# A change to a kernel

A Trainium2 kernel in Tile. Each change is traced through the code before it is run; then its result is given, and at the end why.

## The inputs

The reference program's inputs, by name, type and shape:

~~~text
x: float32 [32, 128, 128]
ctx_1024: float32 [32, 128, 128]
mask_1x1xSxS2_if1: int32 [1, 1, 128, 128]
L0_attn_w_qkv: float32 [384, 128]
L0_attn_w_out: float32 [128, 128]
L0_xattn_Wq: float32 [128, 128]
L0_xattn_bq: float32 [128]
L0_xattn_Wk: float32 [128, 128]
L0_xattn_bk: float32 [128]
L0_xattn_Wv: float32 [128, 128]
L0_xattn_bv: float32 [128]
L0_xattn_Wo: float32 [128, 128]
L0_xattn_bo: float32 [128]
L0_ffn_Wq: float32 [128, 128]
L0_ffn_Wk: float32 [128, 128]
L0_ffn_Wv: float32 [128, 128]
L0_ffn_Wo: float32 [128, 128]
L0_ffn_Wff: float32 [128, 128]
L1_attn_w_qkv: float32 [128, 384]
L1_xattn_Wq: float32 [128, 128]
L1_xattn_bq: float32 [128]
L1_xattn_Wk: float32 [128, 128]
L1_xattn_bk: float32 [128]
L1_xattn_Wv: float32 [128, 128]
L1_xattn_bv: float32 [128]
L1_xattn_Wo: float32 [128, 128]
L1_xattn_bo: float32 [128]
L1_ffn_W_up: float32 [64, 1024]
L1_ffn_A_up: float32 [64, 64, 32]
L1_ffn_B_up: float32 [64, 64, 32]
L1_ffn_scale_up: float32 [1]
L1_ffn_bias_up: float32 [4096]
L1_ffn_W_down: float32 [64, 4096]
L1_ffn_A_down: float32 [64, 32, 64]
L1_ffn_B_down: float32 [64, 32, 64]
L1_ffn_scale_down: float32 [1]
L1_ffn_bias_down: float32 [1024]
L2_attn_w_in: float32 [384, 128]
L2_attn_b_in: float32 [384]
L2_attn_conv_w: float32 [384, 3]
L2_attn_conv_b: float32 [384]
L2_attn_w1: float32 [64, 33]
L2_attn_b1: float32 [64]
L2_attn_w2: float32 [256, 64]
L2_attn_b2: float32 [256]
L2_attn_filt_bias: float32 [2, 128]
L2_attn_filt_decay: float32 [2, 128]
L2_attn_w_out: float32 [128, 128]
L2_attn_b_out: float32 [128]
L2_xattn_W_q: float32 [128, 128]
L2_xattn_b_q: float32 [128]
L2_xattn_W_k: float32 [128, 128]
L2_xattn_b_k: float32 [128]
L2_xattn_W_v: float32 [128, 128]
L2_xattn_b_v: float32 [128]
L2_xattn_W_out: float32 [128, 128]
L2_xattn_b_out: float32 [128]
L2_ffn_W1: float32 [512, 128]
L2_ffn_b1: float32 [512]
L2_ffn_W2: float32 [128, 512]
L2_ffn_b2: float32 [128]
L2_ffn_scale: float32 []
L3_attn_Wq: float32 [128, 1024]
L3_attn_Wk: float32 [128, 1024]
L3_attn_Wv: float32 [128, 1024]
L3_attn_W_pre_th: float32 [16, 16]
L3_attn_W_post_th: float32 [16, 16]
L3_attn_mem_k: float32 [16, 4, 64]
L3_attn_mem_v: float32 [16, 4, 64]
L3_attn_head_scale_params: float32 [1, 16, 1, 1]
L3_attn_Wg: float32 [128, 1024]
L3_attn_bg: float32 [1024]
L3_attn_Wo: float32 [1024, 128]
L3_xattn_wq: float32 [128, 128]
L3_xattn_bq: float32 [128]
L3_xattn_wk: float32 [128, 128]
L3_xattn_bk: float32 [128]
L3_xattn_wv: float32 [128, 128]
L3_xattn_bv: float32 [128]
L3_ffn_Wqkv: float32 [6, 128, 3072]
L3_ffn_q_scale: float32 [6, 64]
L3_ffn_k_scale: float32 [6, 64]
L3_ffn_Wo: float32 [6, 1024, 128]
L3_ffn_ln_g: float32 [6, 128]
L3_ffn_ln_b: float32 [6, 128]
L3_ffn_W1: float32 [6, 128, 682]
L3_ffn_b1: float32 [6, 682]
L3_ffn_W2: float32 [6, 341, 128]
L3_ffn_b2: float32 [6, 128]
~~~

## The kernel

This version passes the check below. Parts that the changes do not touch are left out, as marked.

~~~python
import math
from contextlib import ExitStack
import ml_dtypes
import numpy as np
import concourse.bacc as bacc
import concourse.bass as bass
import concourse.tile as tile
from concourse import mybir
from concourse.bass_utils import run_bass_kernel_spmd
from concourse.masks import make_identity
F32 = mybir.dt.float32
BF16 = mybir.dt.bfloat16
# ... lines 13 to 20 left out
S = 128
# ... lines 22 to 92 left out
def _constants():
# ... lines 94 to 123 left out
    band = np.where((k > q) | (q > k + 32), f(-1.0e30), f(0.0))
    c["half"] = np.concatenate([np.tile(causal, (1, 4)), np.tile(band, (1, 4))], axis=1).astype(bf)
    a, ib, j = (p % 8)[:, None, None], np.arange(16)[None, :, None], np.arange(132)[None, None, :]
    c["mem"] = np.where(8 * ib + a < j - 4, f(FMASK), f(0.0)).reshape(128, 16 * 132)
    hide = np.full((128, 1360), -1.0e30, f)
    for ib in range(16):
        w = 32 * (ib // 4) + 36
        at = (0, 144, 416, 832)[ib // 4] + (ib % 4) * w
        hide[:, at:at + w] = np.where((8 * ib + p % 8)[:, None] < np.arange(w)[None] - 4, f(-1.0e30), f(0.0))
# ... lines 133 to 152 left out
    base = ((half + f(0.4 * 64)) / f(1.4 * 64)).astype(f)
    power = (t - 64) / f(16)
    sc = np.power(base[None, :], power[:, None]).astype(f)
    sc = np.concatenate([sc, sc], -1)
    sgn = np.where(np.arange(64) < 32, f(-1), f(1))
    cos, sin = np.cos(fr).astype(f), (np.sin(fr) * sgn).astype(f)
    c["rot"] = np.stack([np.stack([cos * sc, sin * sc], 1), np.stack([cos / sc, sin / sc], 1)], 1).astype(f)
# ... lines 160 to 167 left out
def _layout(i):
    mats, cols, rows = _mats(i), _cols(i), _rows(i)
    a = {
        "x": i["x"], "ctx": i["ctx_1024"],
        "mask": np.asarray(i["mask_1x1xSxS2_if1"]).reshape(128, 128),
        "mats": np.stack(list(mats.values()), axis=1),
        "cols": np.stack(list(cols.values()), axis=1),
        "rows": np.stack(list(rows.values()))[None],
# ... lines 176 to 222 left out
class General:
    def __init__(self, ctx, tc, i, out, names):
# ... lines 225 to 230 left out
        cp = self.cp = ctx.enter_context(tc.tile_pool(name="const", bufs=1))
        self.X = cp.tile([128, NB, 128], F32, name="X")
        self.load_x()
        def load(key, dt=F32, eng=None):
            src = i[key]
            t = cp.tile(list(src.shape), dt, name=key)
# ... lines 237 to 243 left out
        self.ident = cp.tile([128, 128], F32, name="ident")
        make_identity(nc, self.ident)
        self.identh = cp.tile([128, 2, 128], BF16, name="identh")
        nc.vector.tensor_copy(self.identh[:, 0, :], self.ident)
        nc.vector.tensor_scalar(self.identh[:, 1, :], self.ident, 80.0, None, ALU.mult)
        self.ones = cp.tile([1, 128], F32, name="ones")
        nc.vector.memset(self.ones, 1.0)
        self.eps = cp.tile([128, 1], F32, name="eps")
        nc.vector.memset(self.eps, EPS)
        self.mv = cp.tile([128, NB, 2], F32, name="mv")
        self.rstd = cp.tile([128, NB], F32, name="rstd")
# ... lines 255 to 299 left out
    def mm(self, out, lhsT, rhs, start=True, stop=True):
        self.nc.tensor.matmul(out, lhsT=lhsT, rhs=rhs, start=start, stop=stop)
# ... lines 302 to 337 left out
    def mha(self, pre, cross, scale, causal=False, mask=None, out=True):
        nc, tc = self.nc, self.tc
        ob = f"{pre}_bo" in self.row_at
        with ExitStack() as es:
# ... lines 342 to 354 left out
            for b4 in range(NB // 4):
# ... lines 356 to 385 left out
                for j in range(4):
# ... lines 387 to 389 left out
                    for hf in range(2):
                        sc = self.p2([128, 2, 512], "sc")
                        for u in range(2):
                            g = 32 * (2 * hf + u)
                            self.mm(sc[:, u, :], qT[g:g + 32, c], kTm[g:g + 32, j], stop=not causal)
                            if causal:
                                self.mm(sc[:, u, :], self.identh[:, 1, :], self.half[:, 0:512], start=False)
                        s8 = sc.rearrange("p u (r k) -> p (u r) k", r=4)
# ... lines 398 to 443 left out
    def l0_ffn(self):
        nc, tc = self.nc, self.tc
        scale = 128.0 ** -0.5
        with ExitStack() as es:
# ... lines 448 to 452 left out
            for b4 in range(NB // 4):
# ... lines 454 to 471 left out
                for j in range(4):
                    b = 4 * b4 + j
                    c = slice(128 * j, 128 * j + 128)
                    P = wk.tile([128, 16, 128], F32, tag="P", name="P")
                    for hf in range(2):
                        sc = self.p2([128, 2, 512], "sc")
                        for u in range(2):
                            g = 32 * (2 * hf + u)
                            self.mm(sc[:, u, :], kT[g:g + 32, c], qTm[g:g + 32, j])
                        s8 = sc.rearrange("p u (r k) -> p (u r) k", r=4)
                        mx = wk.tile([128, 8], F32, tag="mx", name="mx")
                        nc.vector.tensor_reduce(mx, s8, AX.X, ALU.max)
                        t = P[:, 8 * hf:8 * hf + 8, :]
# ... lines 485 to 487 left out
                    nc.vector.tensor_reduce(rs, P, AX.X, ALU.add)
# ... lines 489 to 492 left out
                    for h in range(16):
                        self.mm(av[:, h, :], P[:, h, :], vs[:, h, :])
# ... lines 495 to 935 left out
    def l3_attn_one(self, b, wk, w2, dr, raw, rn, x, aw, awo, abg, hide, mv, mix1, mix2, kT):
# ... lines 937 to 991 left out
        nc.vector.tensor_tensor(kept, kept, thr[:, :, 7:8].to_broadcast([128, 9, J]), ALU.is_ge)
# ... lines 993 to 1114 left out
    def band_one(self, b, wk, Z, x, raw, rn, va, wqkv, wo):
# ... lines 1116 to 1118 left out
        qkT = wk.tile([128, 16, 128], F32, tag="qkT", name="qkT")
        for u in range(4):
# ... lines 1121 to 1124 left out
            (nc.vector.tensor_copy if u % 2 else nc.scalar.copy)(qkT[:, 4 * u:4 * u + 4, :], p)
# ... lines 1126 to 1130 left out
        for f in range(2):
            sc = self.p2([128, 2, 4, 128], "sc")
            for e in range(2):
                self.mm(sc[:, e].rearrange("p c k -> p (c k)"), self.identh[:, 0, :], self.half[:, 512:1024],
                        stop=False)
            for c in range(4):
                for e in range(2):
                    r = slice(64 * e, 64 * e + 64)
                    self.mm(sc[:, e, c, :], qkT[r, 4 * f + c, :], qkT[r, 8 + 4 * f + c, :], start=False,
                            stop=c == 3)
            s8 = sc.rearrange("p e c k -> p (e c) k")
# ... lines 1142 to 1161 left out
        H = wk.tile([128, NB, 64], F32, tag="H", name="H", bufs=1)
        for b4 in range(NB // 4):
            p = self.p1([128, 4, 64])
            self.mm(p, self.bg("shift"), Z[:, 4 * b4:4 * b4 + 4, 64:128])
            nc.scalar.copy(H[:, 4 * b4:4 * b4 + 4, :], p)
            for j in range(4):
                b = 4 * b4 + j
                st = self.sp.tile([128, 2, 6], F32, tag="bnst2", name="bnst2")
                nc.vector.bn_stats(st[:, 0, :], Z[:, b, 0:64])
                nc.vector.bn_stats(st[:, 1, :], H[:, b, :])
                nc.vector.bn_aggr(self.mv[:, b, :], st)
        self.rstds()
        for b4 in range(NB // 4):
            xn = wk.tile([128, 4, 128], F32, tag="xn", name="xn")
            for j in range(4):
                b = 4 * b4 + j
                for src, o in ((Z[:, b, 0:64], 0), (H[:, b, :], 64)):
                    nc.vector.tensor_scalar(xn[:, j, o:o + 64], src, self.mv[:, b, 0:1], self.rstd[:, b:b + 1],
                                            ALU.subtract, ALU.mult)
            p = self.p1([128, 512])
            for j in range(4):
                nc.tensor.transpose(p[:, 128 * j:128 * j + 128], xn[:, j, :], self.ident)
            xT = wk.tile([128, 512], F32, tag="xT", name="xT")
            nc.scalar.activation(xT, p, AF.Identity, bias=self.col(f"L3f_b{l}"), scale=self.col(f"L3f_g{l}"))
            us = []
            for c in range(3):
                m = min(128, 341 - 128 * c)
                gp = self.p1([128, 512], "gp")
                self.mm(gp[0:m], w1[:, 341 + 128 * c:341 + 128 * c + m], xT)
                g = wk.tile([128, 512], F32, tag="g", name="g")
                nc.scalar.activation(g[0:m], gp[0:m], AF.Gelu, bias=self.col(f"L3f_b1{l}1{c}")[0:m])
                ap = self.p1([128, 512], "ap")
                self.mm(ap[0:m], w1[:, 128 * c:128 * c + m], xT)
                u = wk.tile([128, 512], F32, tag=f"u{c}", name=f"u{c}")
                nc.vector.scalar_tensor_tensor(u[0:m], ap[0:m], self.col(f"L3f_b1{l}0{c}")[0:m], g[0:m],
                                               ALU.add, ALU.mult)
                us.append((u, m))
            y = self.p1([128, 4, 128], "y")
            for j in range(4):
                for c, (u, m) in enumerate(us):
                    self.mm(y[:, j, :], u[0:m, 128 * j:128 * j + 128], w2[0:m, c, :], start=c == 0, stop=False)
                self.mm(y[:, j, :], self.ones, self.row(f"L3f_b2{l}"), start=False)
            z = Z[:, 4 * b4:4 * b4 + 4, :]
            nc.vector.tensor_tensor(z, z, y, ALU.add)
            if l == DEPTH - 1:
                x = self.X[:, 4 * b4:4 * b4 + 4, :]
                nc.gpsimd.tensor_tensor(x, x, z, ALU.add)
class Lane:
    def __init__(self, engine, tc):
        self.engine, self.tc, self.last = engine, tc, None
    def __getattr__(self, name):
        call = getattr(self.engine, name)
        def run(*a, **k):
            if name == "dma_start":
                return call(*a, **k)
            with self.tc.issue_after(self.last.ins) if self.last is not None else ExitStack():
                self.last = call(*a, **k)
            return self.last
        return run
class Ordered:
    def __init__(self, nc, tc):
        self.nc = nc
        for e in ("tensor", "vector", "scalar", "gpsimd"):
            setattr(self, e, Lane(getattr(nc, e), tc))
    def __getattr__(self, name):
        return getattr(self.nc, name)
class Fast(General):
    LOW, HIGH = 1.0e-20, 1.0e25
    general = False
    def __init__(self, *a):
        super().__init__(*a)
# ... lines 1233 to 1244 stand in the diff
            m = self.mat_at
            cuts = (0, m["L2a_in0"], m["L3x_q"], len(m))
            with self.tc.tile_pool(name="ctxT", bufs=1) as cx:
                self.some_mats(cx, *cuts[0:2])
                self.ctxT = cx.tile([128, NB * 128], F32, name="ctxT")
                with self.tc.tile_pool(name="small0", bufs=4) as self.sp:
                    self.stream((("L0a", "causal"), ("L0x", "cross"), ("L0f", "keys"), ("L1a", "plain"), ("L1x", "masked")),
                                context=True, fresh=True)
            dr = es0.enter_context(self.tc.tile_pool(name="L2ad", bufs=1, space=DRAM))
            self.flt = dr.tile([2, 128, 256], F32, name="flt")
            self.filters()
            with self.tc.tile_pool(name="small3", bufs=4) as self.sp:
                self.l1_ffn()
            with self.tc.tile_pool(name="ctxT1", bufs=1) as cx:
                self.some_mats(cx, *cuts[1:3])
                with self.tc.tile_pool(name="small5", bufs=4) as self.sp:
                    self.l2_attn()
                self.ctxT = cx.tile([128, NB * 128], F32, name="ctxT")
                with self.tc.tile_pool(name="small1", bufs=4) as self.sp:
                    self.stream((("L2x", "cross"),), context=True)
                with self.tc.tile_pool(name="small4", bufs=4) as self.sp:
                    self.l2_ffn()
            with ExitStack() as es:
                self.pools(es, "c")
                self.l3_attn()
            with self.tc.tile_pool(name="small2", bufs=4) as self.sp:
                self.l3_ffn()
    def look(self, recip):
        for f, op in enumerate((ALU.min, ALU.max)):
            self.nc.vector.tensor_reduce(self.cert[:, f, self.ncert:self.ncert + 1], recip, AX.XY, op)
        self.ncert += 1
    def verdict(self):
        nc = self.nc
        ext = self.cp.tile([128, 2], F32, name="ext")
        nc.vector.tensor_reduce(ext[:, 0:1], self.cert[:, 0, :], AX.X, ALU.min)
        nc.vector.tensor_reduce(ext[:, 1:2], self.cert[:, 1, :], AX.X, ALU.max)
        nc.vector.tensor_scalar(ext[:, 0:1], ext[:, 0:1], 1.0 / self.HIGH, None, ALU.is_ge)
        nc.vector.tensor_scalar(ext[:, 1:2], ext[:, 1:2], 1.0 / self.LOW, None, ALU.is_le)
        good = self.cp.tile([128, 1], F32, name="good")
        nc.vector.tensor_tensor(good, ext[:, 0:1], ext[:, 1:2], ALU.mult)
        onec = self.cp.tile([128, 1], F32, name="onec")
        nc.vector.memset(onec, 1.0)
        bad = self.cp.tile([1, 1], I32, name="bad")
        with self.tc.tile_pool(name="psv", bufs=1, space=PSUM) as ps:
            p = ps.tile([1, 1], F32, name="count")
            self.mm(p, good, onec)
            nc.vector.tensor_scalar(bad, p, 127.5, None, ALU.is_lt)
        return bad
    def prepared(self, wk, bank, pre, kind):
        nc = self.nc
        st = {"pre": pre, "kind": kind, "cross": kind in ("cross", "masked"), "out": kind != "plain"}
        if kind in ("causal", "masked"):
            drop = wk.tile([128, 4, 128], BF16, tag="drop", name="drop", bufs=1)
            if kind == "masked":
                mi = wk.tile([128, 128], I32, tag="mi", name="mi", bufs=1)
                nc.sync.dma_start(out=mi, in_=self.i["mask"])
                keep = wk.tile([128, 128], F32, tag="keep", name="keep", bufs=1)
                nc.vector.tensor_scalar(keep, mi, 0, None, ALU.not_equal)
                nc.vector.tensor_scalar(keep, keep, 1.0, 1.0e30, ALU.subtract, ALU.mult)
                p = bank([128, 128], "mp")
                nc.tensor.transpose(p, keep, self.ident)
                for r in range(4):
                    nc.vector.tensor_copy(drop[:, r, :], p)
            else:
                nc.gpsimd.memset(drop, 0.0)
                nc.gpsimd.affine_select(out=drop, in_=drop, pattern=[[0, 4], [1, 128]], compare_op=ALU.is_ge,
                                        fill=-1.0e30, base=0, channel_multiplier=-1)
            st["drop"] = drop.rearrange("p r q -> p (r q)")
        if st["cross"]:
            st["qb"] = qb = wk.tile([128, 4], F32, tag="qb", name="qb")
            nc.vector.tensor_scalar(qb, self.sm("m4"), self.col(f"{pre}_bq"), None, ALU.mult)
# ... lines 1316 to 1329 left out
    def stream(self, stages, context=False, fresh=False):
# ... lines 1331 to 1333 left out
        with ExitStack() as es:
            wk = es.enter_context(tc.tile_pool(name="st", bufs=2))
            one = es.enter_context(tc.tile_pool(name="st1", bufs=1))
            p2 = es.enter_context(tc.tile_pool(name="stp2", bufs=2, space=PSUM))
# ... lines 1338 to 1381 left out
            def queries(g):
# ... lines 1383 to 1421 left out
            def scores(n):
# ... lines 1423 to 1427 left out
                sc = [p2.tile([128, 2, 512], F32, tag="sc", name="sc") for _ in range(2)]
                if drop is not None:
                    for g in range(4):
                        self.mm(sc[g // 2][:, g % 2, :], self.identh[:, 0, :], drop, stop=False)
                for g in range(4):
                    r = slice(32 * g, 32 * g + 32)
                    self.mm(sc[g // 2][:, g % 2, :], s["kT"][r, c], s["qTm"][r, :, j, :], start=drop is None)
                for f in range(2):
                    nc.scalar.activation(PT[:, 8 * f:8 * f + 8, :].rearrange("p h q -> p (h q)"),
                                         sc[f].rearrange("p u k -> p (u k)"), AF.Exp, scale=scale)
# ... lines 1438 to 1451 left out
            def values(n):
# ... lines 1453 to 1505 left out
            def squares(s, y):
# ... lines 1507 to 1523 left out
            def closed(g):
                st, s = T[g // 8], G[g]
                if st["kind"] == "keys":
                    y = product(s, s["oT"], "L0f_o")
                    s["z"] = wk.tile([128, 4, 128], F32, tag="z", name="z")
                    squares(s, y)
# ... lines 1530 to 1550 left out
            def third(g):
                st, s = T[g // 8], G[g]
                if st["kind"] == "keys":
                    y = product(s, s["zT"], "L0f_ff")
                    s["z"] = wk.tile([128, 4, 128], F32, tag="z", name="z")
                    squares(s, y)
# ... lines 1557 to 1566 left out
            def context_group(g):
                t = wk.tile([128, 4, 128], F32, tag="ct", name="ct")
                nc.sync.dma_start(out=t, in_=self.i["ctx"][4 * g:4 * g + 4].rearrange("b s d -> s b d"))
                p = bank([128, 4, 128], "cp")
                for j in range(4):
                    nc.tensor.transpose(p[:, j, :], t[:, j, :], self.ident)
                nc.scalar.copy(self.ctxT[:, 512 * g:512 * g + 512], p.rearrange("p b s -> p (b s)"))
            after = ((last, 10), (units, 9), (third, 8), (second, 7), (units, 6), (closed, 5), (features, 4))
            ahead = ((turned, 5), (queries, 3), (keyed, 2), (valued, 1), (normed, 9))
            for t in range(-9, M + 11):
                n = t - 3
                if 0 <= n < M and n % 2 == 1:
                    outputs(n)
                for fn, at in after:
                    n = t - at
                    if n % 4 == 3 and 0 <= n < M:
                        fn(n // 4)
                if context and -3 <= t < NB - 3 and t % 4 == 1:
                    context_group((t + 3) // 4)
                for fn, at in ahead:
                    n = t + at
                    if n % 4 == 0 and 0 <= n < M:
                        if fn is normed and n % NB == 0:
                            T[n // NB] = self.prepared(wk, bank, *stages[n // NB])
                        fn(n // 4)
                if 0 <= t - 1 < M:
                    summed(t - 1)
                if 0 <= t < M:
                    scores(t)
                for n in (t - 2, t - 1):
                    if 0 <= n < M and (T[n // NB]["kind"] == "keys") == (n == t - 2):
                        values(n)
        self.nc = plain
    def guess(self, wk, v, name):
        nc = self.nc
        y = wk.tile([128, v.shape[-1]], F32, tag="ry" + name, name="ry")
        yi = y.bitcast(I32)
        nc.vector.tensor_scalar(yi, v.bitcast(I32), 1, None, ALU.logical_shift_right)
        nc.vector.tensor_scalar(yi, yi, -1.0, 1597463007.0, ALU.mult, ALU.add)
        return y
    def rsqrt(self, wk, v, name, eng=None, y=None):
        nc, n = self.nc, v.shape[-1]
        eng = eng or nc.vector
        y = self.guess(wk, v, name) if y is None else y
        t = wk.tile([128, n], F32, tag="rt" + name, name="rt")
        for _ in range(3):
            eng.tensor_tensor(t, y, y, ALU.mult)
            if eng is nc.gpsimd:
                eng.tensor_tensor(t, t, v, ALU.mult)
                eng.tensor_scalar(t, t, -0.5, 1.5, ALU.mult, ALU.add)
                eng.tensor_tensor(y, t, y, ALU.mult)
            else:
                eng.scalar_tensor_tensor(t, t, -0.5, v, ALU.mult, ALU.mult)
                eng.scalar_tensor_tensor(y, t, 1.5, y, ALU.add, ALU.mult)
        return y
    def l3_ffn(self):
        if self.general:
            return super().l3_ffn()
        tc, i, plain = self.tc, self.i, self.nc
        nc = self.nc = Ordered(plain, tc)
        N = DEPTH * NB
        with ExitStack() as es:
            one = es.enter_context(tc.tile_pool(name="L3f1", bufs=1))
            wt = es.enter_context(tc.tile_pool(name="L3fw", bufs=2))
            wk = es.enter_context(tc.tile_pool(name="L3f", bufs=2))
            p2 = es.enter_context(tc.tile_pool(name="L3fp2", bufs=3, space=PSUM))
            p1 = es.enter_context(tc.tile_pool(name="L3fp1", bufs=2, space=PSUM))
            def mm(out, lhsT, rhs, start=True, stop=True):
                nc.tensor.matmul(out, lhsT=lhsT, rhs=rhs, start=start, stop=stop)
            def turn(out, src):
                nc.tensor.transpose(out, src, self.ident)
            def bank(shape, name):
                return p1.tile(shape, F32, tag="b", name=name)
            def banks(shape, name):
# ... lines 1641 to 1646 stand in the diff
            uc = one.tile([128, 512], F32, name="uc")
            nc.gpsimd.memset(uc, 1.0)
            for j in range(2):
                nc.gpsimd.memset(zs2[j], 0.0)
                nc.gpsimd.memset(va2[j], 1.0)
            room = wt.tile([128, 6, 512], F32, tag="wqkv", name="room")
            ct, ctxT, xnT, qT, kT, PT = (room[:, k, :] for k in range(6))
            mats = wt.tile([128, 8, 128], F32, tag="wo", name="mats")
            nc.sync.dma_start(out=mats[:, 0:3, :], in_=i["mats"][:, self.mat_at["L3x_q"]:self.mat_at["L3x_q"] + 3, :])
            vx = wt.tile([128, 682], F32, tag="w1", name="vx")[:, 0:516].rearrange("p (j e) -> p j e", j=4)
            nc.gpsimd.memset(vx, 1.0)
            xrc = one.tile([128, NB, 1], F32, name="xrc")
            bv = bank([128, 128], "bv")
            mm(bv, self.ones, self.row("L3x_bv"))
            nc.scalar.copy(mats[:, 3, :], bv)
            R = {}
            def root(g, name):
                v = wk.tile([128, 4], F32, tag="fv", name="fv")
                nc.vector.tensor_scalar(v, self.mv[:, 4 * g:4 * g + 4, 1], EPS, None, ALU.add)
                rn = self.rsqrt(wk, v, name, nc.gpsimd)
                nb = wk.tile([128, 4], F32, tag="xnb", name="xnb")
                nc.gpsimd.tensor_tensor(nb, self.mv[:, 4 * g:4 * g + 4, 0], rn, ALU.mult)
                nc.gpsimd.tensor_scalar(nb, nb, -1.0, 0.0, ALU.mult, ALU.add)
                R[g] = rn, nb
            def normed(g):
                rn, nb = R[g]
                for j in range(4):
                    nc.scalar.activation(Z[:, 4 * g + j, :], self.X[:, 4 * g + j, :], AF.Identity, scale=rn[:, j:j + 1],
                                         bias=nb[:, j:j + 1])
            def x_root(g):
                nc.sync.dma_start(out=ct.rearrange("p (b d) -> p b d", b=4),
                                  in_=i["ctx"][4 * g:4 * g + 4].rearrange("b s d -> s b d"))
                root(g, "x")
            def x_norm(g):
                normed(g)
                x = self.X[:, 4 * g:4 * g + 4, :]
                nc.gpsimd.tensor_tensor(x, x, mats[:, 3, :].unsqueeze(1).to_broadcast([128, 4, 128]), ALU.add)
            def x_turn(g):
                for src, dst, eng in ((Z[:, 4 * g:4 * g + 4, :].rearrange("p b d -> p (b d)"), xnT, nc.vector.tensor_copy),
                                      (ct, ctxT, nc.scalar.copy)):
                    p = bank([128, 512], "xtp")
                    for j in range(4):
                        c = slice(128 * j, 128 * j + 128)
                        turn(p[:, c], src[:, c])
                    eng(dst, p)
            def x_keys(g):
                p = bank([128, 512], "xqp")
                mm(p, mats[:, 0, :], xnT)
                nc.scalar.activation(qT, p, AF.Identity, bias=self.col("L3x_bq"))
                p = bank([128, 512], "xkp")
                mm(p, mats[:, 1, :], ctxT)
                nc.vector.tensor_scalar(kT, p, self.col("L3x_bk"), None, ALU.add)
            def x_scores(g):
                p = bank([128, 4, 128], "xvp")
                for j in range(4):
                    mm(p[:, j, :], ctxT[:, 128 * j:128 * j + 128], mats[:, 2, :])
                nc.scalar.copy(vx[:, :, 0:128], p)
                p = bank([128, 512], "xsp")
                for j in range(4):
                    c = slice(128 * j, 128 * j + 128)
                    mm(p[:, c], kT[:, c], qT[:, c])
                nc.scalar.activation(PT, p, AF.Exp, scale=128.0 ** -0.5)
            def x_values(g):
                for j2 in range(2):
                    b = 4 * g + 2 * j2
                    p = bank([128, 2, 129], "xy")
                    for j in range(2):
                        k = 2 * j2 + j
                        mm(p[:, j, :], PT[:, 128 * k:128 * k + 128], vx[:, k, :])
                    nc.vector.reciprocal(xrc[:, b:b + 2, :], p[:, :, 128:129])
# ... lines 1717 to 1729 left out
                w1 = wt.tile([128, 682], F32, tag="w1", name="w1")
                nc.sync.dma_start(out=w1, in_=i["dw1"][l])
                w2 = wt.tile([128, 3, 128], F32, tag="w2", name="w2")
                nc.sync.dma_start(out=w2, in_=i["dw2"][l])
                dqs = wt.tile([1, 256], F32, tag="dqs", name="dqs", bufs=1)
                nc.sync.dma_start(out=dqs, in_=i["dqs"][:, 256 * l:256 * l + 256])
                p = bank([128, 256], "tabp")
                mm(p, self.ones, dqs)
                tab = wt.tile([128, 2, 2, 64], F32, tag="tab", name="tab")
                nc.vector.tensor_tensor(tab.rearrange("p w c d -> p (w c d)"), p, rot, ALU.mult)
                rs = wt.tile([128, NB, 16], F32, tag="rs", name="rs")
                W[l] = (wqkv, wo, w1, w2, tab, rs)
            def shifted(g):
                p = bank([128, 4, 128], "zT")
                for j in range(4):
                    turn(p[:, j, :], Z[:, 4 * (g % 8) + j, :])
                zs = zs2[g % 2]
                nc.scalar.copy(zs[0:64], p[0:64])
                nc.vector.tensor_copy(zs[64:128, :, 1:128], p[64:128, :, 0:127])
            def queries(n, w):
                x = zs2[n // 4 % 2][:, n % 4, :]
                if w == 0:
                    S[n] = {"raw": wk.tile([128, 32, 64], F32, tag="raw", name="raw", bufs=3),
                            "ss": wk.tile([128, 32], F32, tag="ss", name="ss")}
                pp = banks([128, 16, 64], "qk")
                for u in range(2):
                    c = 1024 * w + 512 * u
                    mm(pp[:, 8 * u:8 * u + 8, :], x, W[n // NB][0][:, c:c + 512])
                S[n]["qk"] = pp
            def squares(n):
                S[n]["sq"] = wk.tile([128, 16, 64], F32, tag="sq", name="sq", bufs=1)
                nc.scalar.activation(S[n]["sq"], S[n]["qk"], AF.Square)
            def back(a):
                return bass.AP(a.tensor, a.offset + 32, [list(a.ap[0]), [64, 1], [-32, 2], [1, 32]])
            def swapped(n, w):
                qk = S[n]["qk"]
                S[n]["t"] = t = wk.tile([128, 16, 2, 32], F32, tag="rt", name="rt")
                o = bass.AP(t.tensor, t.offset + 32, [list(t.ap[0]), [64, 16], [-32, 2], [1, 32]])
                nc.vector.tensor_tensor(o, qk.rearrange("p h (o d) -> p h o d", o=2), back(W[n // NB][4][:, w, 1, :])
                                        .to_broadcast([128, 16, 2, 32]), ALU.mult)
            def rotated(n, w):
                r = S[n]["raw"][:, 16 * w:16 * w + 16, :]
                nc.vector.tensor_tensor(r, S[n]["qk"], W[n // NB][4][:, w, 0, :].unsqueeze(1)
                                        .to_broadcast([128, 16, 64]), ALU.mult)
                nc.gpsimd.tensor_tensor(r, r, S[n]["t"].rearrange("p h o d -> p h (o d)"), ALU.add)
            def summed(n, w):
                nc.vector.tensor_reduce(S[n]["ss"][:, 16 * w:16 * w + 16], S[n]["sq"], AX.X, ALU.add)
            def scaled(n):
                s = S[n]
                v = wk.tile([128, 32], F32, tag="ssv", name="ssv")
                nc.vector.tensor_scalar(v, s["ss"], 1e-24, None, ALU.max)
                rn = self.rsqrt(wk, v, "s", nc.gpsimd)
                nc.gpsimd.tensor_tensor(s["raw"], s["raw"], rn.unsqueeze(2).to_broadcast([128, 32, 64]), ALU.mult)
            def turned(n, us):
                s = S[n]
                flat = s["raw"].rearrange("p h d -> p (h d)")
                if us[0] == 0:
                    s["qkT"] = wk.tile([128, 16, 128], F32, tag="qkT", name="qkT")
                for u in us:
                    p = bank([128, 4, 128], "rT")
                    for c in range(4):
                        o = 512 * u + 128 * c
                        turn(p[:, c, :], flat[:, o:o + 128])
                    (nc.vector.tensor_copy if u % 2 else nc.scalar.copy)(s["qkT"][:, 4 * u:4 * u + 4, :], p)
            def valued(n):
                vp = banks([128, 16, 64], "vp")
                for u in range(2):
                    mm(vp[:, 8 * u:8 * u + 8, :], zs2[n // 4 % 2][:, n % 4, :],
                       W[n // NB][0][:, 2048 + 512 * u:2560 + 512 * u])
                nc.scalar.copy(va2[n % 2][:, :, 0:64], vp)
            def scores(n):
# ... lines 1801 to 1819 stand in the diff
                s["ao"] = ao = wk.tile([128, 2, 4, 2, 64], F32, tag="ao", name="ao", bufs=1)
                for f in range(2):
                    av = banks([128, 2, 512], "av")
                    a5 = av[:, :, 0:260].rearrange("p e (c d) -> p e c d", c=4)
                    for c in range(4):
                        for e in range(2):
                            for t in range(2):
                                q = slice(64 * t, 64 * t + 64)
                                mm(a5[q, e, c, :], s["P"][f][:, 4 * e + c, q], va[:, 8 * f + 2 * c + e, :])
                    r = rs[:, n % NB, 8 * f:8 * f + 8].rearrange("p (e c o) -> p e c o", e=2, o=1)
                    nc.vector.reciprocal(r, a5[:, :, :, 64:65])
                    nc.vector.tensor_tensor(ao[:, f].rearrange("p c e d -> p e c d"), a5[:, :, :, 0:64],
                                            r.to_broadcast([128, 2, 4, 64]), ALU.mult)
            def features(n):
                s = S[n]
                o = s["ao"].rearrange("p f c e d -> p (f c e d)")
                s["oT"] = oT = wk.tile([128, 8, 128], F32, tag="oT", name="oT", bufs=1)
                for u in range(2):
                    p = bank([128, 4, 128], "oTp")
                    for c in range(4):
                        k = 128 * (4 * u + c)
                        turn(p[:, c, :], o[:, k:k + 128])
                    nc.scalar.copy(oT[:, 4 * u:4 * u + 4, :], p)
            def projected(n):
                oT = S.pop(n)["oT"]
                wo, rs = W[n // NB][1], W[n // NB][5]
                y = bank([128, 128], "y")
                for c in range(8):
                    mm(y, oT[:, c, :], wo[:, c, :], start=c == 0, stop=c == 7)
                z = Z[:, n % NB, :]
                nc.vector.tensor_tensor(z, z, y, ALU.add)
                if n % NB == NB - 1:
                    self.look(rs)
            def ff_norm(g):
                b = slice(4 * (g % 8), 4 * (g % 8) + 4)
                p = bank([128, 4, 64], "hp")
                mm(p, self.bg("shift"), Z[:, b, 64:128])
                zh = wk.tile([128, 4, 128], F32, tag="zh", name="zh", bufs=1)
                nc.gpsimd.tensor_copy(zh[:, :, 0:64], Z[:, b, 0:64])
                nc.scalar.copy(zh[:, :, 64:128], p)
                mv = wk.tile([128, 4, 2], F32, tag="fmv", name="fmv")
                for j in range(4):
                    st = self.sp.tile([128, 6], F32, tag="bnst", name="bnst")
                    nc.vector.bn_stats(st, zh[:, j, :])
                    nc.vector.bn_aggr(mv[:, j, :], st)
                v = wk.tile([128, 4], F32, tag="fv", name="fv")
                nc.vector.tensor_scalar(v, mv[:, :, 1], EPS, None, ALU.add)
                rn = self.rsqrt(wk, v, "f", nc.gpsimd)
                nb = wk.tile([128, 4], F32, tag="fnb", name="fnb")
                nc.gpsimd.tensor_tensor(nb, mv[:, :, 0], rn, ALU.mult)
                nc.gpsimd.tensor_scalar(nb, nb, -1.0, 0.0, ALU.mult, ALU.add)
                F[g] = {"xn": zh, "nb": nb, "rn": rn, "gs": [], "u": []}
            def ff_normed(g):
                zh, nb, rn = F[g]["xn"], F[g]["nb"], F[g]["rn"]
                for j in range(4):
                    nc.scalar.activation(zh[:, j, :], zh[:, j, :], AF.Identity, scale=rn[:, j:j + 1], bias=nb[:, j:j + 1])
            def ff_turn(g):
                l = g // 8
                p = bank([128, 512], "xp")
                for j in range(4):
                    turn(p[:, 128 * j:128 * j + 128], F[g]["xn"][:, j, :])
                xT = wk.tile([128, 512], F32, tag="zh", name="xT", bufs=1)
                nc.scalar.activation(xT, p, AF.Identity, bias=self.col(f"L3f_b{l}"), scale=self.col(f"L3f_g{l}"))
                F[g]["xT"] = xT
            def ff_gates(g):
                l = g // 8
                w1, xT = W[l][2], F[g]["xT"]
                for c in range(3):
                    m = min(128, 341 - 128 * c)
                    gp = bank([128, 512], "gp")
                    mm(gp[0:m], w1[:, 341 + 128 * c:341 + 128 * c + m], xT)
                    t = wk.tile([128, 512], F32, tag="g", name="g", bufs=3)
                    nc.scalar.activation(t[0:m], gp[0:m], AF.Gelu, bias=self.col(f"L3f_b1{l}1{c}")[0:m])
                    F[g]["gs"].append((t, m))
            def ff_up(g):
                l = g // 8
                w1, xT = W[l][2], F[g]["xT"]
                for c, (t, m) in enumerate(F[g]["gs"]):
                    ap = bank([128, 512], "ap")
                    mm(ap[0:m], w1[:, 128 * c:128 * c + m], xT)
                    u = uc if c == 2 else wk.tile([128, 512], F32, tag=f"u{c}", name=f"u{c}", bufs=1)
                    nc.vector.scalar_tensor_tensor(u[0:m], ap[0:m], self.col(f"L3f_b1{l}0{c}")[0:m], t[0:m],
                                                   ALU.add, ALU.mult)
                    F[g]["u"].append(u)
            def ff_down(g):
                l = g // 8
                w2, us = W[l][3], F.pop(g)["u"]
                y = bank([128, 4, 128], "fy")
                for j in range(4):
                    for c, u in enumerate(us):
                        m = (128, 128, 86)[c]
                        mm(y[:, j, :], u[0:m, 128 * j:128 * j + 128], w2[0:m, c, :], start=c == 0, stop=c == 2)
                b = slice(4 * (g % 8), 4 * (g % 8) + 4)
                z = Z[:, b, :]
                nc.vector.tensor_tensor(z, z, y, ALU.add)
                if l == DEPTH - 1:
                    x = self.X[:, b, :]
                    nc.gpsimd.tensor_tensor(x, x, z, ALU.add)
            weights(0)
# ... lines 1919 to 1925 stand in the diff
                    weights(t // NB + 1)
                for fn, lag, *a in steps:
                    if 0 <= t - lag < N:
                        fn(t - lag, *a)
                for fn, lag in blocks:
                    n = t - lag
                    if n % 4 == 3 and 0 <= n < N:
                        fn(n // 4)
                for fn, at in ahead:
                    n = t + at
                    if n % 4 == 0 and 0 <= n < NB:
                        fn(n // 4)
                if t % 4 == 3 and 0 <= t + 1 < N:
                    shifted((t + 1) // 4)
                if 0 <= t - 2 < N:
                    valued(t - 2)
        self.nc = plain
    WID = (36, 68, 100, 132)
    AT = [sum((36, 68, 100, 132)[:q]) * 4 for q in range(4)]
    PAT = (0, 144, 416, 832)
    def l3_attn(self):
        if self.general:
            return super().l3_attn()
        tc, i, plain = self.tc, self.i, self.nc
        nc = self.nc = Ordered(plain, tc)
        J, WID, AT, PAT = 132, self.WID, self.AT, self.PAT
        with ExitStack() as es:
            wk = es.enter_context(tc.tile_pool(name="L3a", bufs=2))
            one = es.enter_context(tc.tile_pool(name="L3a1", bufs=1))
            dr = es.enter_context(tc.tile_pool(name="L3ad", bufs=2, space=DRAM))
            aw = one.tile([128, 4, 1024], F32, name="aw")
            nc.sync.dma_start(out=aw, in_=i["aw"].rearrange("d (w e) -> d w e", w=4))
            awo = one.tile([128, 8, 128], F32, name="awo")
            nc.sync.dma_start(out=awo, in_=i["awo"])
            hb = one.tile([128, 8], F32, name="hb")
            nc.sync.dma_start(out=hb, in_=i["abgT"])
            nc.vector.tensor_scalar(hb, hb, 0.5, None, ALU.mult)
            hide = one.tile([128, 1360], BF16, name="hide")
            nc.sync.dma_start(out=hide, in_=i["c_hide"])
            hide2 = one.tile([128, 748], F32, name="hide2")
            nc.sync.dma_start(out=hide2, in_=i["c_hide2"])
            pick = one.tile([128, 16], F32, name="pick")
            nc.sync.dma_start(out=pick, in_=i["c_pick"])
            own = one.tile([128, 16], F32, name="own")
            nc.sync.dma_start(out=own, in_=i["c_own"])
            mvr = one.tile([128, 1024], F32, name="mvr")
            nc.sync.dma_start(out=mvr, in_=i["amvr"])
            ath = one.tile([128, 48], F32, name="ath")
            nc.sync.dma_start(out=ath, in_=i["ath"])
            a8 = self.sm("a8").unsqueeze(1).to_broadcast([128, 16, 8])
            mix1 = one.tile([128, 16, 8], F32, name="mix1")
            nc.vector.scalar_tensor_tensor(mix1, ath[:, 0:16].unsqueeze(2).to_broadcast([128, 16, 8]), 10.0, a8,
                                           ALU.mult, ALU.mult)
            nc.vector.scalar_tensor_tensor(ath[:, 16:32], ath[:, 16:32], 0.5, ath[:, 32:48], ALU.mult, ALU.mult)
            mix2 = one.tile([128, 16, 8], F32, name="mix2")
            nc.vector.tensor_tensor(mix2, ath[:, 16:32].unsqueeze(2).to_broadcast([128, 16, 8]), a8, ALU.mult)
            mix1, mix2 = (m.rearrange("p h a -> p (h a)") for m in (mix1, mix2))
            kT2 = [one.tile([128, 8, J], F32, name=f"kT{j}") for j in range(2)]
            mk = wk.tile([4, 16, 64], F32, tag="raw", name="mk")
            nc.sync.dma_start(out=mk, in_=i["amk"].rearrange("m (h d) -> m h d", h=16))
            sq = wk.tile([4, 16, 64], F32, tag="sq", name="msq")
            nc.vector.tensor_tensor(sq, mk, mk, ALU.mult)
            ss = wk.tile([4, 16], F32, tag="mss", name="mss", bufs=1)
            nc.vector.tensor_reduce(ss, sq, AX.X, ALU.add)
            self.l2scale(ss)
            nc.vector.tensor_tensor(mk, mk, ss.unsqueeze(2).to_broadcast([4, 16, 64]), ALU.mult)
            p = self.p1([128, 8, 4])
            mkf = mk.rearrange("m h d -> m (h d)")
            for c in range(8):
                nc.tensor.transpose(p[:, c, :], mkf[:, 128 * c:128 * c + 128], self.ident[0:4, 0:4])
            for k in kT2:
# ... lines 1997 to 2021 left out
            def queries(n, w):
# ... lines 2023 to 2074 left out
            def mixed(n):
# ... lines 2076 to 2079 left out
                for u, parts in enumerate((((0, 0, 416), (416, 0, 400)), ((816, 0, 264), (1080, 0, 264)))):
                    p = self.p2([128, 2, 512], "mp")
                    for v, (at, _, m) in enumerate(parts):
                        w = 416 if u == 0 else 264
                        h = (416 * v if u == 0 else 832 + 264 * v)
                        self.mm(p[:, v, 0:w], self.identh[:, 0, :], hide[:, h:h + w], stop=False)
# ... lines 2086 to 2128 left out
            def kept(n):
# ... lines 2130 to 2133 left out
                for ib in range(7, 16):
                    m = 8 * ib + 12
                    t = s["thr"][:, ib - 7:ib - 6] if ib < 14 else s["top"][:, ib - 14, 7:8]
                    nc.vector.scalar_tensor_tensor(seg(ex, ib, 0, m), seg(e2, ib, 0, m), t, seg(ex, ib, 0, m),
                                                   ALU.is_ge, ALU.mult, accum_out=d[:, ib:ib + 1])
# ... lines 2139 to 2208 left out
            steps = ((weighted, 5), (ranked_above, 3, range(0, 4)), (gated, 5), (ranked_above, 3, range(4, 8)), (mixed, 2),
                     (scaled, 1), (turned, 1), (outputs, 5), (dots, 1), (divided, 4), (negated, 2), (spread, 4),
                     (ranked_below, 3), (kept, 3), (normed, -1), (queries, 0, 0), (queries, 0, 1), (across, -1),
# ... lines 2212 to 2249 left out
    def l1_ffn(self):
# ... lines 2251 to 2253 left out
        with ExitStack() as es:
# ... lines 2255 to 2257 left out
            p2 = es.enter_context(tc.tile_pool(name="L1fp2", bufs=3, space=PSUM))
# ... lines 2259 to 2409 left out
    def l2_ffn(self):
# ... lines 2411 to 2414 left out
        with ExitStack() as es:
            wk = es.enter_context(tc.tile_pool(name="L2f", bufs=2))
            one = es.enter_context(tc.tile_pool(name="L2f1", bufs=1))
            p2 = es.enter_context(tc.tile_pool(name="L2fp2", bufs=2, space=PSUM))
# ... lines 2419 to 2427 left out
            sc, bias = self.col("scale_lora"), msk[:, 20:21]
            s1 = one.tile([128, 1], F32, name="s1")
            nc.vector.scalar_tensor_tensor(s1, bias, 1.0, sc, ALU.subtract, ALU.mult)
# ... lines 2431 to 2497 left out
            def updates(g):
# ... lines 2499 to 2505 left out
                nc.vector.tensor_scalar(s["u"], u, sc, None, ALU.mult)
# ... lines 2507 to 2572 left out
    def l2_attn(self):
# ... lines 2574 to 2577 left out
        with ExitStack() as es:
# ... lines 2579 to 2667 left out
            def projected(g):
# ... lines 2669 to 2702 left out
            for g in range(G):
                if g + 1 < G:
                    turned(g + 1)
                projected(g)
# ... lines 2707 to 2729 left out
~~~

## The check

Each version is built for the chip and then run in the instruction-level simulator with its race detector on. The run must end, and the outputs must be finite and agree with the reference within bounds. A version can fail by a data race, a semaphore race, a deadlock, NaN or inf, wrong values, a read of memory that it has not written, or a refusal by the build. The simulator fills memory that was never written with NaN and refuses most reads of bytes that still belong to an earlier tile. Tile gives a tile its slot at its first write; tiles of one tag take their slots in the order in which the code first writes them, while other ready work may be reordered; a deadlock over slots is found when the kernel is built.

## Change 1, to the kernel above

~~~diff
--- before.py
+++ after.py
@@ -1233,12 +1233,6 @@
         nc, cp = self.nc, self.cp
         self.cert = cp.tile([128, 2, 16], F32, name="cert")
         nc.vector.memset(self.cert, 1.0)
-        self.bandT = cp.tile([128, 4, 128], BF16, name="bandT")
-        nc.gpsimd.memset(self.bandT, 0.0)
-        for sign, base in ((1, 0), (-1, 32)):
-            nc.gpsimd.affine_select(out=self.bandT, in_=self.bandT, pattern=[[0, 4], [sign, 128]],
-                                    compare_op=ALU.is_ge, fill=-1.0e30, base=base, channel_multiplier=-sign)
-        self.bandT = self.bandT.rearrange("p c q -> p (c q)")
         self.ncert = 0
     def all(self):
         with ExitStack() as es0:
@@ -1641,6 +1635,11 @@
                 return p2.tile(shape, F32, tag="b", name=name)
             rot = one.tile([128, 256], F32, name="rot")
             nc.sync.dma_start(out=rot, in_=i["c_rot"].rearrange("s w c d -> s (w c d)"))
+            band = one.tile([128, 128], F32, name="band")
+            nc.gpsimd.memset(band, 1.0)
+            for sign, base in ((1, 0), (-1, 32)):
+                nc.gpsimd.affine_select(out=band, in_=band, pattern=[[sign, 128]], compare_op=ALU.is_ge, fill=0.0,
+                                        base=base, channel_multiplier=-sign)
             Z = one.tile([128, NB, 128], F32, name="Z")
             zs2 = [one.tile([128, 4, 128], F32, name=f"zs{j}") for j in range(2)]
             va2 = [one.tile([128, 16, 65], F32, name=f"va{j}") for j in range(2)]
@@ -1801,19 +1800,19 @@
                 s = S[n]
                 qkT = s["qkT"]
                 sc = [banks([128, 2, 4, 128], "sc") for _ in range(2)]
-                for f in range(2):
-                    for e in range(2):
-                        mm(sc[f][:, e].rearrange("p c q -> p (c q)"), self.identh[:, 0, :], self.bandT, stop=False)
                 s["P"] = []
                 for f in range(2):
                     for c in range(4):
                         for e in range(2):
                             r = slice(64 * e, 64 * e + 64)
-                            mm(sc[f][:, e, c, :], qkT[r, 8 + 4 * f + c, :], qkT[r, 4 * f + c, :], start=False, stop=c == 3)
+                            mm(sc[f][:, e, c, :], qkT[r, 8 + 4 * f + c, :], qkT[r, 4 * f + c, :])
                     P = wk.tile([128, 8, 128], F32, tag="P", name="P", bufs=4)
                     nc.scalar.activation(P.rearrange("p h q -> p (h q)"), sc[f].rearrange("p e c q -> p (e c q)"), AF.Exp,
                                          scale=8.0)
                     s["P"].append(P)
+            def banded(n):
+                for P in S[n]["P"]:
+                    nc.vector.tensor_tensor(P, P, band.unsqueeze(1).to_broadcast([128, 8, 128]), ALU.mult)
             def values(n):
                 s = S[n]
                 va, rs = va2[n % 2], W[n // NB][5]
@@ -1919,7 +1918,7 @@
             ahead = ((normed, 3), (x_values, 5), (x_scores, 6), (x_keys, 7), (x_turn, 8), (x_norm, 9), (x_root, 10))
             steps = ((features, 5), (summed, 1, 1), (scaled, 1), (queries, 0, 0), (squares, 0), (swapped, 0, 0),
                      (rotated, 0, 0), (turned, 2, (0, 1)), (scores, 3), (summed, 0, 0), (turned, 2, (2, 3)),
-                     (queries, 0, 1), (squares, 0), (swapped, 0, 1), (rotated, 0, 1), (projected, 5), (values, 4))
+                     (banded, 3), (queries, 0, 1), (squares, 0), (swapped, 0, 1), (rotated, 0, 1), (projected, 5), (values, 4))
             blocks = ((ff_normed, 7), (ff_turn, 8), (ff_down, 11), (ff_up, 10), (ff_gates, 9), (ff_norm, 6))
             for t in range(-10, N + 12):
                 if 0 <= t < N and t % NB == NB - 4 and t // NB + 1 < DEPTH:
~~~

### Trace

1. Hunks in order.
 - `Fast` set-up: the BF16 `bandT` of [128, 4, 128], 1024 bytes a partition in the const pool, goes with its memset and two selects.
 - `l3_ffn` set-up: a new F32 tile `band` [128, 128], 512 bytes a partition in pool `one`, holding 1.0 and 0.0.
 - `scores`: four mask matmuls go, and the sixteen score matmuls take the default `start=True, stop=True`.
 - New `banded(n)`: in-place VectorE multiply of both tiles of tag "P" by the broadcast `band`.
 - `steps`: `(banded, 3)` is placed after the second `turned`.

2. Names. Does anything printed still read `self.bandT`? Its only printed reader was the removed mask matmul in `scores`. `band_one` reads `self.half`, which is a different buffer. The omitted lines are not visible, so they support nothing either way. `ncert` is still set in the same place.

3. Geometry of the new mask. `pattern=[[sign, 128]]`, `channel_multiplier=-sign`, base 0 gives q - k >= 0, where partition is k and column is q. The second select gives 32 - q + k >= 0. Kept cells hold 1.0 where k <= q <= k + 32, and the rest are filled with 0.0. For k=0 columns 0 to 32 stay; for k=64, 64 to 96; for k=127, only 127. That is the same band as before, and the tile is fully written by the memset before the selects. All of these accesses are on GpSimd to SBUF, so no PSUM operand is involved.

4. PSUM accumulation. `sc` is [128, 2, 4, 128] F32: 4096 bytes, so each `e` is one bank. With `start=True` on each `c`, the matmul for c=1 clears the written bits of the whole bank. Does that destroy c=0's columns? According to the Trainium skill's page on PSUM, `first_mm` clears bits and not data. Each column group receives exactly one matmul, with K = 64 rows, so nothing later accumulates onto c=0. The columns 0-127, 128-255, 256-383 and 384-511 are each written once. Products are intact.

5. Row tiles. The e=0 matmuls use partitions 0-63 and e=1 uses 64-127. They alternate, but e also selects the bank, so within one `sc` tile the two row tiles never meet in a bank. The f=0 and f=1 tiles are separate allocations. The activation reading `sc[f]` depends on all eight matmuls through the tile history, and Tile orders it.

6. Order of `banded`. At t=3, `scores(0)` writes two P tiles, then `banded(0)` reads and rewrites them. At t=4, `scores(1)` takes the other two of four slots, `banded(1)` runs, and then `values(0)` reads slots 0 and 1. At t=5, `projected(0)` pops S[0], after its P has been used; `scores(2)` needs slot 0, whose last reader is `values(0)`, issued a trip earlier. A middle trip t=20 has scores and banded on 17 and values on 16. On the last trips, `banded(N-1)` at t=N+2 precedes `values(N-1)` at t=N+3. No cycle appears: the vector lane's banded waits only on scalar exps already ahead of it.

7. Operands of the multiply. P is [128, 8, 128] F32 in SBUF, and `band.unsqueeze(1).to_broadcast([128, 8, 128])` matches it. Both inputs start at partition 0, so the quadrant hazard for two SBUF inputs does not arise. Output equals the first input with an identical pattern; `tensor_tensor` has no 2-port mode, so no half-split overlap arises. Legal.

8. Values entering the exp. Previously, masked cells carried about -1e30 before `AF.Exp, scale=8.0`, so they became 0. Now every cell of the 128 x 128 score goes through the exp raw. Are raw scores bounded? The rows are normalised: `squares` takes the Square of the projected `qk` before rotation, `scaled` applies the reciprocal root to `raw`. However, `raw` has by then been multiplied by the table `tab`, built from `rot`.

9. Follow `rot`. `sc = np.power(base[None, :], power[:, None])`, with power = (t - 64)/16, and the stack holds `cos * sc` for w=0 (queries) and `cos / sc` for w=1 (keys). The norm does not remove this factor, as it was summed from the unrotated values. For dimension d the product q·k therefore carries base^((q - k)/16). The line defining `half` is left out, but `base` is (half + 25.6)/89.6, which for a half of 0 is 0.2857, and below 1 for any half under 64.
 - q=k: factor 1.
 - q=k+32: 0.2857^2 = 0.082, inside the band and small.
 - q=0, k=127: 0.2857^(-7.94), about e^(1.253 x 7.94) = e^9.94, about 2 x 10^4.
 So the cells removed by the causal side of the mask are the ones where the factor grows.

10. Size of a raw masked score. A normalised 64-element row has entries near 1/8, products near 1/64. One dimension with factor 2 x 10^4 contributes about 300 with either sign; a neighbour with half = 2 has base 0.308 and factor about 1.1 x 10^4, contributing about 180. Multiplied by 8, typical magnitudes are in the thousands. Fp32 exp overflows past about 88.7, that is a score above 11. Already at k - q = 80 the leading factor is 3.5^5 = 525, giving about 8 per dimension before summing several dimensions. With 16 heads and many blocks, roughly half of the far cells are positive, so overflow is met in the first block. The learned factors in `dqs` are unseen, but they would have to be tiny to cancel 10^3 or more.

11. What happens to the infinities. The Trainium skill's ScalarE page describes clamping to per-function saturation results for out-of-range input; for exp the large-positive result is treated here as infinity, as +Inf input gives +Inf. `banded` then computes inf x 0.0 = NaN on VectorE for those cells. `values` contracts over all 128 key partitions, so `a5[q, e, c, :]` for small q takes in the NaN; the count column does too, as its `va` entry is 1.0. The reciprocal and `ao` are NaN, and `projected` adds it into `Z`.

12. Can a later line rescue it? `look(rs)` collects the reciprocals for `verdict`, which may lead to the `General` path; how it is used is left out. Even so, the inf is produced in P and the NaN in P, av and Z on the way.

13. Space: 1024 bytes leave the const pool and 512 enter `one`, so the total in this phase falls. Closed.

14. Weighing. Steps 2 to 7 and 13 show no ordering, accumulation or build fault. Steps 9 to 11 show an overflow that does not depend on schedule: non-causal cells grow through the position scaling, become infinite in the exp, and turn to NaN when multiplied by zero. The forecast is a failure by non-finite values, met first at `banded(0)` or its exp.

Verdict before the run: it produces NaN or inf (chance of passing: 4 in 100).

### Result

The version produced NaN or inf.

~~~text
NonfiniteError: dt.float32@sc_28498_set:[[1024, 128], [1, 1024]]_acted has 4299 nonfinite elements, 3.279876708984375%
~~~

## Trying a fix

Steps 8 to 10 found this fault. The message's [1024, 128] `sc` is one half's input to `AF.Exp` in `scores`, and its 4299 nonfinite elements of 131072 are overflowed exps, caught before `banded`. The scores need an upper cap before the exp, since `banded` runs too late.

~~~diff
--- before.py
+++ after.py
@@ -1808,6 +1808,7 @@
                             mm(sc[f][:, e, c, :], qkT[r, 8 + 4 * f + c, :], qkT[r, 4 * f + c, :])
                     P = wk.tile([128, 8, 128], F32, tag="P", name="P", bufs=4)
-                    nc.scalar.activation(P.rearrange("p h q -> p (h q)"), sc[f].rearrange("p e c q -> p (e c q)"), AF.Exp,
-                                         scale=8.0)
+                    flat = P.rearrange("p h q -> p (h q)")
+                    nc.vector.tensor_scalar(flat, sc[f].rearrange("p e c q -> p (e c q)"), 10.0, None, ALU.min)
+                    nc.scalar.activation(flat, flat, AF.Exp, scale=8.0)
                     s["P"].append(P)
             def banded(n):
~~~

Capped at 10, a score gives at most e^80, about 5.5 x 10^34: finite, and zero after `banded`. A capped score inside the band still lifts its sum above `HIGH`, 1.0e25, so the certificate keeps its meaning. No tile is added. VectorE becomes the first writer of P, in the same tag order, and every lane follows program order, so a cycle is unlikely. Left-out readers of P remain a small risk. Chance of passing: 90 in 100.

The patched version passed the check.

The run confirms that capping the scores before `AF.Exp` is enough for the check; the patched version was not run on a chip. It cures the fault, and the change stays: no mask matmuls, `banded` kept. It gives up a direct path from PSUM to the exp: VectorE now passes over each half first, and ScalarE waits for it. A cap written in place on `sc[f]` would be another place, untried.

## Why change 1 failed

The deciding rule: the check refuses the exp's own nonfinite result, as the `_acted` message shows, before `banded` runs, and a multiplicative mask after an exp cannot undo an overflow anyway, as inf x 0.0 is NaN, so the exp's input must already be bounded. Before the change the `self.bandT` matmuls did that, by putting -1e30 into the masked scores.

The Trainium skill's ScalarE page says that exp overflows far positive. A chip would make the same NaN wherever that result is infinite, since `banded` multiplies it by 0.0; neither version was run on one.

The trace in hindsight. Steps 8 to 10 decided it; their numbers recount correctly: 0.2857, 525, about 20,000, and a limit near 11.

Step 6 is false in "waits only on scalar exps": `banded` also reads `band`, written by `nc.gpsimd.affine_select`. Step 2 is false in "Its only printed reader was the removed mask matmul": the removed set-up also read it through `in_=self.bandT` and `rearrange`. Neither slip alters the finding.

Steps 9 and 10 used trial values of `half`, whose defining line is left out. Step 11 guessed the infinite saturation result; the message shows nonfinite values without saying whether they are inf or NaN. The patched version, which caps only the large scores and passes, bears out the overflow. Step 14 left "`banded(0)` or its exp" open; the `_acted` name points to the exp. That the first block is met, in step 10, is not shown.

To carry over. When a change moves an additive mask before an exp to a multiplication by zero after it, bound the raw scores of the masked cells, including factors such as rotary scaling that grow there, against the fp32 limit of exp.
